# One-hot construction on VectorE split into groups of four tiles and interleaved with the ranking and selection stages of the source counting sort

A Trainium2 kernel in raw Bass, reviewed for correctness before it was run.

## The reference

~~~python
import numpy as np
import jax
import jax.numpy as jnp
def _softmax(x, axis=-1):
    return jax.nn.softmax(x, axis=axis)
def _gelu(x):
    return jax.nn.gelu(x, approximate=True)
def _silu(x):
    return jax.nn.silu(x)
def _sigmoid(x):
    return jax.nn.sigmoid(x)
def _layernorm(x, axis=-1, eps=1e-05):
    m = jnp.mean(x, axis=axis, keepdims=True)
    v = jnp.var(x, axis=axis, keepdims=True)
    return (x - m) / jnp.sqrt(v + eps)
def _scatter_add(tgt, idx, src, axis=0):
    return tgt.at[idx].add(src)
def _segment_sum(src, seg, n):
    return jax.ops.segment_sum(src, seg, n)
kernel_name = 'mk_gnn_resnorm_d4_gnn_r8_39497f'
def setup_inputs(seed: int=0):
    np.random.seed(seed)
    _w = jnp.asarray
    def _rec_inputs():
        import jax
        import jax.numpy as jnp
        _gk = jax.random.key(seed)
        x = -0.000202 + 1 * jax.random.normal(jax.random.fold_in(_gk, 1), (12500, 64), jnp.float32)
        src = jax.random.randint(jax.random.fold_in(_gk, 2), (200000,), 0, 12500, jnp.int32)
        dst = jax.random.randint(jax.random.fold_in(_gk, 3), (200000,), 0, 12500, jnp.int32)
        _o = jnp.argsort(dst, stable=True)
        src = src[_o]
        dst = dst[_o]
        edge_attr_16 = 0.000196303 + 1.00016 * jax.random.normal(jax.random.fold_in(_gk, 12), (200000, 16), jnp.float32)
        edge_attr_32 = -5.16925e-05 + 1.00005 * jax.random.normal(jax.random.fold_in(_gk, 13), (200000, 32), jnp.float32)
        edge_weight = jax.random.uniform(jax.random.fold_in(_gk, 15), (200000,), jnp.float32, 0.0, 0.999999)
        return (x, src, dst, edge_attr_16, edge_attr_32, edge_weight)
    x, src, dst, edge_attr_16, edge_attr_32, edge_weight = _rec_inputs()
    def _L0_gnn_setup():
        import jax, jax.numpy as jnp
        import numpy as np
        N_NODES = 12500
        N_EDGES = 200000
        D_FEAT = 64
        key = jax.random.key(seed)
        k1, k2, k3 = jax.random.split(key, 3)
        x = jax.random.normal(k1, (N_NODES, D_FEAT), dtype=jnp.float32)
        edge_index = jax.random.randint(k2, (2, N_EDGES), 0, N_NODES, dtype=jnp.int64)
        edge_attr = jax.random.uniform(k3, (N_EDGES,), dtype=jnp.float32)
        return {'x': x, 'edge_index': edge_index, 'edge_attr': edge_attr}
    _L0_gnn_all = _L0_gnn_setup()
    _L0_gnn_in = {k: v for k, v in _L0_gnn_all.items() if k in ()}
    del _L0_gnn_all
    def _L1_gnn_setup():
        import jax, jax.numpy as jnp
        import numpy as np
        N_NODES = 12500
        N_EDGES = 400000
        EDGE_OUT = 32
        HID = 128
        NODE_OUT = 64
        N_GRAPHS = 16
        key = jax.random.key(seed)
        ks = jax.random.split(key, 9)
        x = jax.random.normal(ks[0], (N_NODES, 64), dtype=jnp.float32)
        edge_index = jax.random.randint(ks[1], (2, N_EDGES), 0, N_NODES, dtype=jnp.int64)
        edge_attr = jax.random.normal(ks[2], (N_EDGES, EDGE_OUT), dtype=jnp.float32)
        u = jax.random.normal(ks[3], (N_GRAPHS, 1), dtype=jnp.float32)
        batch = jnp.sort(jax.random.randint(ks[4], (N_NODES,), 0, N_GRAPHS, dtype=jnp.int64))
        d_in = 3 * EDGE_OUT + 1
        W1 = jax.random.normal(ks[5], (d_in, HID), dtype=jnp.float32) / np.sqrt(d_in)
        b1 = jnp.zeros((HID,), dtype=jnp.float32)
        W2 = jax.random.normal(ks[6], (HID, NODE_OUT), dtype=jnp.float32) / np.sqrt(HID)
        b2 = jnp.zeros((NODE_OUT,), dtype=jnp.float32)
        return {'x': x, 'edge_index': edge_index, 'edge_attr': edge_attr, 'u': u, 'batch': batch, 'W1': W1, 'b1': b1, 'W2': W2, 'b2': b2}
    _L1_gnn_all = _L1_gnn_setup()
    _L1_gnn_in = {k: v for k, v in _L1_gnn_all.items() if k in ('u', 'W1', 'b1', 'W2', 'b2')}
    del _L1_gnn_all
    def _L2_gnn_setup():
        import jax, jax.numpy as jnp
        import numpy as np
        N_NODES = 12500
        def gcn_conv(x, edge_index, W, b, num_nodes):
            src = jnp.concatenate([edge_index[0], jnp.arange(num_nodes, dtype=edge_index.dtype)])
            dst = jnp.concatenate([edge_index[1], jnp.arange(num_nodes, dtype=edge_index.dtype)])
            deg = jax.ops.segment_sum(jnp.ones_like(dst, dtype=x.dtype), dst, num_segments=num_nodes)
            dinv = jnp.where(deg > 0, jax.lax.rsqrt(deg), 0.0)
            norm = dinv[src] * dinv[dst]
            h = x @ W
            msg = h[src] * norm[:, None]
            out = jax.ops.segment_sum(msg, dst, num_segments=num_nodes)
            return out + b
        key = jax.random.key(seed)
        k1, k2, k3, k4, k5, k6 = jax.random.split(key, 6)
        d_in, d_hid, d_out = (64, 64, 64)
        x = jax.random.normal(k1, (N_NODES, d_in), dtype=jnp.float32)
        edge_index = jax.random.randint(k2, (2, 125000), 0, N_NODES, dtype=jnp.int64)
        W1 = jax.random.normal(k3, (d_in, d_hid), dtype=jnp.float32) / np.sqrt(d_in)
        b1 = jnp.zeros((d_hid,), dtype=jnp.float32)
        W2 = jax.random.normal(k4, (d_hid, d_out), dtype=jnp.float32) / np.sqrt(d_hid)
        b2 = jnp.zeros((d_out,), dtype=jnp.float32)
        return {'x': x, 'edge_index': edge_index, 'W1': W1, 'b1': b1, 'W2': W2, 'b2': b2}
    _L2_gnn_all = _L2_gnn_setup()
    _L2_gnn_in = {k: v for k, v in _L2_gnn_all.items() if k in ('W1', 'b1', 'W2', 'b2')}
    del _L2_gnn_all
    def _L3_gnn_setup():
        import jax, jax.numpy as jnp
        import numpy as np
        N, E = (12500, 200000)
        IN_DIM, OUT_DIM, EDGE_DIM, H = (64, 64, 16, 4)
        HD = OUT_DIM // H
        NEG_SLOPE = 0.2
        EPS_SOFTMAX = 1e-08
        EPS_LN = 1e-05
        key = jax.random.key(seed)
        ks = jax.random.split(key, 8)
        return {'x': jax.random.normal(ks[0], (N, IN_DIM), jnp.float32), 'edge_index': jax.random.randint(ks[1], (2, E), 0, N, jnp.int64 if jax.config.jax_enable_x64 else jnp.int32), 'edge_attr': jax.random.normal(ks[2], (E, EDGE_DIM), jnp.float32), 'W_node': jax.random.normal(ks[3], (IN_DIM, OUT_DIM), jnp.float32) / np.sqrt(IN_DIM), 'W_edge': jax.random.normal(ks[4], (EDGE_DIM, H), jnp.float32) / np.sqrt(EDGE_DIM), 'attn_src': jax.random.normal(ks[5], (H, HD), jnp.float32), 'attn_dst': jax.random.normal(ks[6], (H, HD), jnp.float32), 'ln_gamma': jnp.ones((OUT_DIM,), jnp.float32), 'ln_beta': jnp.zeros((OUT_DIM,), jnp.float32)}
    _L3_gnn_all = _L3_gnn_setup()
    _L3_gnn_in = {k: v for k, v in _L3_gnn_all.items() if k in ('W_node', 'W_edge', 'attn_src', 'attn_dst', 'ln_gamma', 'ln_beta')}
    del _L3_gnn_all
    return {'x': x, 'src': src, 'dst': dst, 'edge_attr_16': edge_attr_16, 'edge_attr_32': edge_attr_32, 'edge_weight': edge_weight, 'L1_gnn_u': _L1_gnn_in['u'], 'L1_gnn_W1': _L1_gnn_in['W1'], 'L1_gnn_b1': _L1_gnn_in['b1'], 'L1_gnn_W2': _L1_gnn_in['W2'], 'L1_gnn_b2': _L1_gnn_in['b2'], 'L2_gnn_W1': _L2_gnn_in['W1'], 'L2_gnn_b1': _L2_gnn_in['b1'], 'L2_gnn_W2': _L2_gnn_in['W2'], 'L2_gnn_b2': _L2_gnn_in['b2'], 'L3_gnn_W_node': _L3_gnn_in['W_node'], 'L3_gnn_W_edge': _L3_gnn_in['W_edge'], 'L3_gnn_attn_src': _L3_gnn_in['attn_src'], 'L3_gnn_attn_dst': _L3_gnn_in['attn_dst'], 'L3_gnn_ln_gamma': _L3_gnn_in['ln_gamma'], 'L3_gnn_ln_beta': _L3_gnn_in['ln_beta']}
def reference(x, src, dst, edge_attr_16, edge_attr_32, edge_weight, L1_gnn_u, L1_gnn_W1, L1_gnn_b1, L1_gnn_W2, L1_gnn_b2, L2_gnn_W1, L2_gnn_b1, L2_gnn_W2, L2_gnn_b2, L3_gnn_W_node, L3_gnn_W_edge, L3_gnn_attn_src, L3_gnn_attn_dst, L3_gnn_ln_gamma, L3_gnn_ln_beta):
    import jax
    import jax.numpy as jnp
    def _L0_gnn_ref(x, edge_index, edge_attr):
        import jax, jax.numpy as jnp
        import numpy as np
        N_NODES = 12500
        N_EDGES = 200000
        D_FEAT = 64
        row, col = (edge_index[0], edge_index[1])
        B = jnp.exp(-edge_attr)
        msgs = B[:, None] * x[col]
        out = jax.ops.segment_sum(msgs, row, num_segments=N_NODES)
        return out
    def _L1_gnn_ref(x, edge_index, edge_attr, u, batch, W1, b1, W2, b2):
        import jax, jax.numpy as jnp
        import numpy as np
        N_NODES = 12500
        N_EDGES = 400000
        EDGE_OUT = 32
        HID = 128
        NODE_OUT = 64
        N_GRAPHS = 16
        N = x.shape[0]
        row = edge_index[0]
        seg_sum = jax.ops.segment_sum(edge_attr, row, num_segments=N)
        seg_max = jax.ops.segment_max(edge_attr, row, num_segments=N)
        cnt = jax.ops.segment_sum(jnp.ones((edge_attr.shape[0], 1), edge_attr.dtype), row, num_segments=N)
        seg_mean = seg_sum / jnp.maximum(cnt, 1.0)
        seg_max = jnp.where(cnt > 0, seg_max, 0.0)
        h = jnp.concatenate([seg_sum, seg_max, seg_mean, u[batch]], axis=1)
        h = jax.nn.relu(h @ W1 + b1)
        return h @ W2 + b2
    def _L2_gnn_ref(x, edge_index, W1, b1, W2, b2):
        import jax, jax.numpy as jnp
        import numpy as np
        N_NODES = 12500
        def gcn_conv(x, edge_index, W, b, num_nodes):
            src = jnp.concatenate([edge_index[0], jnp.arange(num_nodes, dtype=edge_index.dtype)])
            dst = jnp.concatenate([edge_index[1], jnp.arange(num_nodes, dtype=edge_index.dtype)])
            deg = jax.ops.segment_sum(jnp.ones_like(dst, dtype=x.dtype), dst, num_segments=num_nodes)
            dinv = jnp.where(deg > 0, jax.lax.rsqrt(deg), 0.0)
            norm = dinv[src] * dinv[dst]
            h = x @ W
            msg = h[src] * norm[:, None]
            out = jax.ops.segment_sum(msg, dst, num_segments=num_nodes)
            return out + b
        n = x.shape[0]
        h = jax.nn.relu(gcn_conv(x, edge_index, W1, b1, n))
        out = jax.nn.relu(gcn_conv(h, edge_index, W2, b2, n))
        return out
    def _L3_gnn_ref(x, edge_index, edge_attr, W_node, W_edge, attn_src, attn_dst, ln_gamma, ln_beta):
        import jax, jax.numpy as jnp
        import numpy as np
        N, E = (12500, 200000)
        IN_DIM, OUT_DIM, EDGE_DIM, H = (64, 64, 16, 4)
        HD = OUT_DIM // H
        NEG_SLOPE = 0.2
        EPS_SOFTMAX = 1e-08
        EPS_LN = 1e-05
        n = x.shape[0]
        src, dst = (edge_index[0], edge_index[1])
        h = (x @ W_node).reshape(n, H, HD)
        a_src_node = jnp.einsum('nhd,hd->nh', h, attn_src)
        a_dst_node = jnp.einsum('nhd,hd->nh', h, attn_dst)
        e_score = edge_attr @ W_edge
        attn = a_src_node[src] + a_dst_node[dst] + e_score
        attn = jnp.where(attn >= 0, attn, NEG_SLOPE * attn)
        attn_max = jnp.zeros((n, H), attn.dtype).at[dst].max(attn)
        attn = jnp.exp(attn - attn_max[dst])
        attn_sum = jnp.zeros((n, H), attn.dtype).at[dst].add(attn)
        attn = attn / (attn_sum[dst] + EPS_SOFTMAX)
        msg = h[src] * attn[:, :, None]
        out = jnp.zeros((n, H, HD), h.dtype).at[dst].add(msg).reshape(n, OUT_DIM)
        y = out + h.reshape(n, OUT_DIM)
        mu = jnp.mean(y, axis=-1, keepdims=True)
        var = jnp.mean((y - mu) ** 2, axis=-1, keepdims=True)
        return (y - mu) * jax.lax.rsqrt(var + EPS_LN) * ln_gamma + ln_beta
    edge_index = jnp.stack([src, dst])
    batch0 = jnp.zeros((12500,), jnp.int32)
    x = _layernorm(x + _L0_gnn_ref(x, edge_index, edge_weight), axis=-1)
    x = _layernorm(x + _L1_gnn_ref(x, edge_index, edge_attr_32, L1_gnn_u, batch0, L1_gnn_W1, L1_gnn_b1, L1_gnn_W2, L1_gnn_b2), axis=-1)
    x = _layernorm(x + _L2_gnn_ref(x, edge_index, L2_gnn_W1, L2_gnn_b1, L2_gnn_W2, L2_gnn_b2), axis=-1)
    x = _layernorm(x + _L3_gnn_ref(x, edge_index, edge_attr_16, L3_gnn_W_node, L3_gnn_W_edge, L3_gnn_attn_src, L3_gnn_attn_dst, L3_gnn_ln_gamma, L3_gnn_ln_beta), axis=-1)
    return x
_drawn_inputs = setup_inputs
def setup_inputs(seed=0):
    import zlib
    import numpy as np
    out = dict(_drawn_inputs(seed))
    spreads = {'L1_gnn_b1': (0.0, 0.1),
     'L1_gnn_b2': (0.0, 0.1),
     'L2_gnn_b1': (0.0, 0.1),
     'L2_gnn_b2': (0.0, 0.1),
     'L3_gnn_ln_gamma': (1.0, 0.2),
     'L3_gnn_ln_beta': (0.0, 0.1)}
    factors = {}
    for name, (base, spread) in spreads.items():
        noise = np.random.default_rng([zlib.crc32(name.encode()), seed]).standard_normal(out[name].shape)
        drawn = base * np.exp(spread * noise) if base else spread * noise
        out[name] = jnp.asarray(drawn.astype(out[name].dtype))
    for name, factor in factors.items():
        out[name] = (out[name] * factor).astype(out[name].dtype)
    return out
~~~

## The kernel before

This version passed the check below.

Parts that the change does not touch are left out, as marked.

~~~python
import concourse.bass as bass
from concourse import mybir
from contextlib import ExitStack
P = 128
N_NODES, N_EDGES, D = 12500, 200000, 64
KN = -(-N_NODES // P)
NP = KN * P
J = 16
Q = 4
NB = -(-N_EDGES // (P * 2 * J))
L = NB * 2 * J
R = 4
NBLK = 2 * NB
CHUNKS = tuple((c, min(c + P, L)) for c in range(0, L, P))
TURNS, REST = NBLK // R, NBLK % R
EP = P * L
E32, E16, HEADS, HID = 32, 16, 4, 128
HD = D // HEADS
LOW = 128
HIGH = NP // LOW
TW = D + E32 + 1
W01 = D + 2 * E32
W3 = D + HEADS
W3S = D + 2 * HEADS
HS = HD + 1
GT = 4
PARTS = ((0, 28), (28, 56), (56, 84), (84, KN))
PK = max(c1 - c0 for c0, c1 in PARTS)
HUGE = 3.4e38
NOWHERE = float(1 << 22)
SPAN = L // (2 * J)
HALVES = ((0, KN // 2 + 1), (KN // 2 + 1, KN))
LOOKS = (NB // 2, 5 * NB // 6)
f32, bf16, i32 = mybir.dt.float32, mybir.dt.bfloat16, mybir.dt.int32
ALU, ACT, AX = mybir.AluOpType, mybir.ActivationFunctionType, mybir.AxisListType
AT = bass.IndirectOffsetOnAxis
ADDED = {
# ... lines 38 to 44 left out
PASSES, CONVS = ("src", "c1", "c2", "at"), ("c1", "c2", "at")
ORDER = dict.fromkeys(ADDED, PASSES)
# ... lines 47 to 52 left out
DENSE = [("mlp", 0)]
# ... lines 54 to 61 left out
FIRST, FIRST_MLP, UNIT = {}, {}, {}
# ... lines 63 to 66 left out
NORM_STEPS = ("centre", "square", "var", "scale")
VAR_STEP = NORM_STEPS.index("var")
# ... lines 69 to 79 left out
class Steps:
    def __init__(self, sem, per, base=0):
        self.sem, self.per, self.base = sem, per, base
    def turn(self, i):
        self.i, self.k = i, 0
    def done(self, ins):
        ins.then_inc(self.sem, 1)
        self.k += 1
        return self.k
    def value(self, k):
        return self.i * self.per + (k + self.base)
def bc(ap, n):
    return ap.rearrange("p (a o) -> p a o", o=1).to_broadcast([ap.shape[0], ap.shape[1], n])
def bf(ap, n):
    return ap.rearrange("p (o a) -> p o a", o=1).to_broadcast([ap.shape[0], n, ap.shape[1]])
def program(nc, a, out):
    with ExitStack() as ctx:
        def sb(name, shape, dt=f32):
            return ctx.enter_context(nc.sbuf_tensor(name, shape, dt))
        def ps(name, shape):
            return ctx.enter_context(nc.psum_tensor(name, shape, f32))
        def sem(name):
            return ctx.enter_context(nc.semaphore(name))
        def dram(name, shape, dt=f32):
            return nc.dram_tensor(name, shape, dt, kind="Internal").ap()
# ... lines 105 to 227 left out
        iota_lo = early["il"].bitcast(bf16).rearrange("p (n t) -> p n t", t=Q)
        def in_groups(table):
            return table.rearrange("p (g n) t -> p g n t", g=1).to_broadcast([P, J // Q, table.shape[1], Q])
        def spread(digit, n):
            return digit.rearrange("p (g o t) -> p g o t", o=1, t=Q).to_broadcast([P, J // Q, n, Q])
        def one(onehot, k):
            return onehot[:, k // Q, :, k % Q]
        late = carve(hrows, [(f"tb{h}", J * TW) for h in range(R)])
# ... lines 236 to 257 left out
        S = {}
# ... lines 259 to 283 left out
        def _(sp):
# ... lines 285 to 293 left out
            for r in range(0, L // J):
                if r % 14 == 0:
                    sp.dma_start(rows_of(x_at_start, D)[:, r * J * D:(r + 14) * J * D]
                                 .rearrange("p (n z) -> p n z", n=14),
                                 bf(zeros, 14)).then_inc(s("zeroed"), 16)
            sp.dma_start(rows_of(adst_at_start, HEADS).rearrange("p (n z) -> p n z", n=7),
                         bf(zeros[:, 0:L * HEADS // 7], 7)).then_inc(s("zeroed"), 16)
            for g, rows_g in states.items():
                sp.dma_start(rows_g[EP:EP + 1, :], zeros[0:1, 0:rows_g.shape[1]]).then_inc(s("zero_rows"), 16)
            def col(v):
                return v.rearrange("(n o) -> n o", o=1)
# ... lines 305 to 353 left out
            for n in range(NBLK):
                h = n % 2
                if n >= 2:
                    sp.wait_ge(s("hi_t_ready"), n - 1)
                sp.dma_start(hi_in[h], to_all(hi_rows, n, HIGH)).then_inc(s(f"hi_in{h}"), 16)
                if n >= 2:
                    sp.wait_ge(s("ranked"), n - 1)
# ... lines 361 to 407 left out
            for g, w in (("c1", D), ("c2", D), ("at", W3S)):
                tw = W3 if g == "at" else D
                for p in range(len(PARTS)):
                    c0, c1 = columns(p)
                    sp.wait_ge(s("table"), upto(g, "table") + p + 1)
                    held = hrows if g == "at" else conv_rows
                    sp.dma_start(table[g].rearrange("(p k) w -> p k w", p=P)[:, c0:c1, :],
# ... lines 415 to 442 left out
        def _(pool):
# ... lines 444 to 507 left out
            for g, w in (("c1", D), ("c2", D), ("at", W3)):
                if g == "at":
                    for p in range(len(PARTS)):
                        pool.wait_ge(s("table"), upto("at", "table") + p + 1)
                        for k in range(*columns(p)):
                            pool.indirect_dma_start(out=adst_at_start, out_offset=AT(ap=start_i[:, k:k + 1], axis=0),
# ... lines 514 to 539 left out
        def turned_act(act, g, p, i):
# ... lines 541 to 543 left out
            if g == "c2":
                ins = act.activation(to, got, ACT.Relu, bias=bc1[:, 0:1])
            else:
                ins = act.activation(to, got, ACT.Copy)
            ins.then_inc(s("group_t"), 1)
        def hidden_act(act, p, i):
            n, at = groups(p)[i][1], FIRST_MLP["mlp", p] + i
# ... lines 551 to 556 left out
        def mask_spread(act, g, n):
            w = W3 if g == "at" else D
            if n >= 2:
                act.wait_ge(s("summed"), upto(g, "summed") + n - 1)
            act.activation(features(f"mask{n % 2}", w)[:, :, 1:J + 1], bf(same_dst[:, n * J:(n + 1) * J], w), ACT.Copy)\
               .then_inc(s("mask_spread"), 1)
        def rows_back(act, g, n):
# ... lines 564 to 570 left out
        def conv_act(act, g):
            act.wait_ge(s("masks_zeroed"), 1)
            for n in range(NBLK):
                r = n % R
                mask_spread(act, g, n)
# ... lines 576 to 579 left out
                if n:
                    rows_back(act, g, n - 1)
            rows_back(act, g, NBLK - 1)
        def attention_act(act):
            def edges_turned(n):
# ... lines 585 to 590 left out
            edges_turned(0)
            for n in range(NBLK):
                if n + 1 < NBLK:
                    mask_spread(act, "at", n + 1)
                    edges_turned(n + 1)
# ... lines 596 to 598 left out
                if n:
                    rows_back(act, "at", n - 1)
            rows_back(act, "at", NBLK - 1)
            act.wait_ge(s("at_chunk_args"), 1)
            act.activation(chunk_t1[0:W3S, :], chunk_t1[0:W3S, :], ACT.Exp).then_inc(s("at_chunk_exp"), 1)
# ... lines 604 to 607 left out
        def _(act):
            act.wait_ge(s("pivots_ready"), 1)
            act.dma_start(bound["dst", "start"], diag[0:HIGH, :]).then_inc(s("pivots_out"), 16)
            act.wait_ge(s("pivots_out"), 16)
            act.dma_start(pivot_no[:, :], by_node(bound["dst", "start"])).then_inc(s("pivots_in"), 16)
# ... lines 613 to 627 left out
            def snapped(n):
                act.wait_ge(s("hist_added"), n + 1)
                for q in range(J // Q):
                    ins = act.activation(snap[n % 2][:, q * Q * LOW:(q + 1) * Q * LOW], hist4[q], ACT.Copy)
                ins.then_inc(s("snap_ready"), 1)
            def hi_t_of(n):
                digit = hi_in[n % 2]
                act.wait_ge(s(f"hi_in{n % 2}"), (n // 2 + 1) * 16)
                act.activation(digit, digit, ACT.Abs, bias=rowno_h[0:HIGH, 0:1]).then_inc(s("hi_apart"), 1)
                act.wait_ge(s("hi_apart"), n + 1)
                act.activation(hi_t[n % 2], digit, ACT.Relu, bias=ones[0:HIGH, 0:1], scale=-1.0)\
                   .then_inc(s("hi_t_ready"), 1)
            snapped(0)
            hi_t_of(0)
            for n in range(NBLK):
                if n + 1 < NBLK:
                    snapped(n + 1)
                    hi_t_of(n + 1)
                if n >= R:
                    act.wait_ge(*scattered(n))
                for k in range(J):
                    t = n * J + k
                    if k % Q == 0:
                        act.wait_ge(s("v_tiles"), t + Q)
                    ins = act.activation(rows[n % R][:, k, 0:D], xb[n % 2][:, k, :], ACT.Copy, scale=decay[:, t:t + 1])
                ins.then_inc(s("scaled"), 1)
            act.wait_ge(s("degree_ready"), 1)
            act.activation(dinv[:, :], degree[:, :], ACT.Sqrt).then_inc(s("dinv_root"), 1)
# ... lines 656 to 681 left out
        def _(pe):
            def row_offsets(n):
                pe.wait_ge(s("row_totals"), n + 1)
                pe.matmul(p_small[0:HIGH, 0:1], after[0:HIGH, 0:HIGH], ends_sb[:, LOW - 1:LOW], start=True,
                          stop=True).then_inc(s("row_offsets"), 1)
            pe.wait_ge(s("consts"), 1)
            for h in range(2):
                pe.wait_ge(s("pivot_onehots"), h + 1)
                for k in range(J):
                    last = pe.matmul(hist[0], one(oh_hi[h], k), one(oh_lo[h], k), start=h + k == 0,
                                     stop=h + k == J)
            last.then_inc(s("hist_ready"), 1)
# ... lines 694 to 697 left out
            for c, (t0, t1) in enumerate(CHUNKS):
                if c >= 3:
                    pe.wait_ge(s("ids_copied"), 2 * (c - 3) + 2)
                pe.matmul(bank[1 + c % 3][0:t1 - t0, 0:P], src_f[:, t0:t1], ident[:, :], start=True, stop=True,
                          is_transpose=True).then_inc(s("ids_spread"), 1)
                pe.matmul(bank[4 + c % 3][0:t1 - t0, 0:P], digits["src", "hi"][:, t0:t1], ident_b[:, :],
                          start=True, stop=True).then_inc(s("ids_spread"), 1)
            pe.wait_ge(s("hist_read"), 1)
            pe.wait_ge(s("ids_copied"), 2 * len(CHUNKS))
            for q in range(J // Q):
                pe.matmul(hist4[q], zero_b[:, 0:HIGH], bf(zero_b[:, 0:LOW], Q), start=True, stop=False)
            def body(i):
                for h in range(2):
                    pe.wait_ge(s("onehots"), i * 2 + h + 1)
                    for k in range(J):
                        last = pe.matmul(hist[k], one(oh_hi[h], k), one(oh_lo[h], k), start=False, stop=False)
                    last.then_inc(s("onehots_used"), 1)
            turns(pe, body)
            for q in range(J // Q):
                last = pe.matmul(hist4[q], zero_b[:, 0:HIGH], bf(zero_b[:, 0:LOW], Q), start=False, stop=True)
            last.then_inc(s("hist_ready"), 1)
            row_offsets(1)
            pe.wait_ge(s("base_ready"), 1)
            for q in range(J // Q):
                last = pe.matmul(hist4[q], ident[0:HIGH, 0:HIGH], bases[:, q * Q * LOW:(q + 1) * Q * LOW], start=True,
                                 stop=True)
            last.then_inc(s("hist_added"), 1)
            for n in range(NBLK):
                h = n % 2
                pe.wait_ge(s("tile_onehots"), n + 1)
                pe.wait_ge(s("snap_ready"), n + 1)
                for k in range(J):
                    last = pe.matmul(hist[k], one(oh_hi[h], k), one(oh_lo[h], k), start=False, stop=True,
                                     skip_group_check=True)
                last.then_inc(s("hist_added"), 1)
                pe.wait_ge(s("hi_t_ready"), n + 1)
                for q in range(J // Q):
                    if n:
                        pe.wait_ge(s("selected"), (n - 1) * (J // Q) + q + 1)
                    for k in range(q * Q, (q + 1) * Q):
                        at = slice(k * P, (k + 1) * P)
                        last = pe.matmul(p_cnt[q][:, k % Q * P:(k % Q + 1) * P], hi_t[h][:, at], snap[h][:, at],
                                         start=True, stop=True)
# ... lines 741 to 764 left out
            def turn_group(g, p, i):
# ... lines 766 to 769 left out
                for t in range(n):
                    rows_in = source(g, c0 + t * (1 if g == "mlp" else 2))
                    last = pe.matmul(bank[1 + q][0:rows_in.shape[1], t * P:(t + 1) * P], rows_in, ident[:, :],
                                     start=True, stop=True, is_transpose=True)
                last.then_inc(s("turned"), 1)
            def dense(g, p):
# ... lines 776 to 778 left out
                for i in range(len(groups(p))):
# ... lines 780 to 793 left out
                    for t in range(n):
                        w_out = w.shape[1]
                        last = pe.matmul(bank[5 + at % 2][:, t * w_out:(t + 1) * w_out], turned[:, t * P:(t + 1) * P], w[:, :],
                                         start=True, stop=True)
# ... lines 798 to 817 left out
                                     start=True, stop=True, is_transpose=True)
                last.then_inc(s("edges_turned"), 1)
            pe.wait_ge(s("at_begun"), 1)
            pe.wait_ge(s("wedge_in"), 16 * (J // 2))
            for n in range(NBLK):
                turn_edges(n)
                pe.wait_ge(s("edges_t"), n + 1)
                if n >= 2:
                    pe.wait_ge(s("scores_read"), n - 1)
                for m in range(2):
                    last = pe.matmul(p_score[n % 2][:, m * J // 2 * HEADS:(m + 1) * J // 2 * HEADS],
                                     a16t[n % 2][:, m * P:(m + 1) * P], wedge[:, :], start=True, stop=True)
                last.then_inc(s("edges_scored"), 1)
            carries("at", W3S)
        @block.vector
        def _(v):
            chain = [0]
            def link(ins):
                chain[0] += 1
                ins.then_inc(s("v_chain"), 1)
                v.wait_ge(s("v_chain"), chain[0])
            def tell(name, n=1):
                v.sem_inc(s(name), n)
            v.wait_ge(s("iotas"), 3)
            link(v.tensor_copy(iota[:, :], iota_i[:, :]))
            link(v.tensor_copy(rowno[:, :], rowno_i[:, :]))
            link(v.tensor_scalar(rowno_l[:, :], rowno[:, :], float(L), None, ALU.mult))
            link(v.tensor_scalar(rowno_h[:, :], rowno[:, :], float(-LOW), None, ALU.mult))
            link(v.tensor_scalar(ident[:, :], iota[:, :], rowno[:, 0:1], None, ALU.is_equal))
            link(v.tensor_copy(ident_b[:, :], ident[:, :]))
            link(v.tensor_scalar(before[:, :], iota[:, :], rowno[:, 0:1], None, ALU.is_lt))
            link(v.tensor_scalar(after[:, :], iota[:, :], rowno[:, 0:1], None, ALU.is_gt))
            link(v.memset(ones[:, :], 1.0))
            link(v.tensor_copy(iota_lo, bc(iota[:, 0:LOW], Q)))
            link(v.tensor_scalar(iota_hi, bc(iota[:, 0:HIGH], Q), float(LOW), None, ALU.mult))
            link(v.memset(edge_ends[:, 0:1], -1.0))
            link(v.memset(zero_b[:, :], 0.0))
            link(v.tensor_copy(node_no[:, :], node_no_i[:, :]))
            link(v.memset(nend["dst"][:, KN - 1:KN], float(EP)))
            tell("consts")
            def split(o, ids, n):
                link(v.tensor_scalar(t_i[:, 0:n], ids, LOW - 1, None, ALU.bitwise_and))
                link(v.tensor_copy(digits[o, "lo"][:, 0:n], t_i[:, 0:n]))
                link(v.tensor_scalar(t_i[:, 0:n], ids, -LOW, None, ALU.bitwise_and))
                link(v.tensor_copy(digits[o, "hi"][:, 0:n], t_i[:, 0:n]))
            def onehots(o, h, at):
                v.tensor_tensor(oh_hi[h], in_groups(iota_hi), spread(digits[o, "hi"][:, at], HIGH), ALU.is_equal)
                return v.tensor_tensor(oh_lo[h], in_groups(iota_lo), spread(digits[o, "lo"][:, at], LOW), ALU.is_equal)
            v.wait_ge(s("dst_loaded"), 32)
            split("dst", dst_i[:, 1:L + 1].rearrange("p (i b) -> p i b", b=SPAN)[:, :, 0], 2 * J)
            for h in range(2):
                onehots("dst", h, slice(h * J, (h + 1) * J)).then_inc(s("pivot_onehots"), 1)
            v.wait_ge(s("src_loaded"), 16)
            split("src", src_in, L)
            for w in ("hi", "lo"):
                link(v.memset(digits["src", w][:, L:L + J], 0.0))
            link(v.memset(src_f[:, L:L + J], 0.0))
            link(v.tensor_copy(src_f[:, 0:L], src_in))
            tell("ids_ready")
            link(v.tensor_tensor(same_dst[:, :], dst_i[:, 1:L + 1], dst_i[:, 0:L], ALU.is_equal))
            def of_nodes(o):
                if o == "src":
                    link(v.tensor_tensor(has[o][:, :], nend[o][:, :], nstart[o][:, :], ALU.is_gt))
                link(v.scalar_tensor_tensor(out=tmpk[:, :], in0=nend[o][:, :], scalar=-1.0 - EP, in1=has[o][:, :],
                                            op0=ALU.add, op1=ALU.mult))
                link(v.tensor_scalar(tmpk[:, :], tmpk[:, :], float(EP), None, ALU.add))
                link(v.tensor_copy(end_i[o][:, :], tmpk[:, :]))
            def fix_index(o, continues):
                v.wait_ge(s(f"first_end_{o}"), 16)
                end, inside = fix_tmp[:, 0:1], fix_tmp[:, 1:2]
                link(v.tensor_scalar(end, first_end[o][:, :], -1.0, None, ALU.add))
                link(v.tensor_copy(fix_from[o][:, :], end))
                link(v.tensor_tensor(inside, end, rowno_l[:, :], ALU.subtract))
                link(v.tensor_scalar(inside, inside, float(L), None, ALU.is_lt))
                link(v.tensor_tensor(inside, inside, continues, ALU.mult))
                link(v.tensor_scalar(inside, inside, -NOWHERE, NOWHERE, ALU.mult, ALU.add))
                link(v.tensor_tensor(inside, inside, end, ALU.add))
                link(v.tensor_copy(fix_to[o][:, :], inside))
                tell("fix_index")
            def node_starts(m):
                c0, c1 = HALVES[m]
                v.wait_ge(s(f"near_in{m}"), 16 * (c1 - c0))
                lower, count = below[:, 0:c1 - c0, :], tmpk[:, c0:c1]
                link(v.tensor_tensor(lower, near[:, c0:c1, :], bc(node_no[:, c0:c1], SPAN), ALU.is_lt))
                link(v.tensor_reduce(count, lower, AX.X, ALU.add))
                link(v.scalar_tensor_tensor(out=nstart["dst"][:, c0:c1], in0=pivot_no[:, c0:c1], scalar=float(SPAN),
                                            in1=count, op0=ALU.mult, op1=ALU.add))
                if m == 0:
                    tell("first_starts")
                e0, e1 = max(c0 - 1, 0), c1 - 1
                link(v.tensor_copy(nend["dst"][:, e0:e1], nstart["dst"][:, e0 + 1:c1]))
                if c1 == KN:
                    v.wait_ge(s("last_ends_in"), 16)
# ... lines 911 to 923 left out
            def flags_of_dst():
                link(v.tensor_tensor(flag[:, :], dst_i[:, 1:2], dst_i[:, L:L + 1], ALU.is_equal))
                link(v.tensor_tensor(flag[:, :], flag[:, :], same_dst[:, 0:1], ALU.mult))
                v.wait_ge(s("pivots_out"), 16)
                link(v.tensor_scalar(diag[:, :], ident[:, :], flag[:, 0:1], None, ALU.mult))
                tell("flag")
                v.wait_ge(s("flagrow"), upto("dst", "flagrow") + 1)
                link(v.tensor_copy(flagrow["dst"][:, :], p_small[:, 128:256]))
            for n, o in enumerate(("dst", "src")):
                def body(i):
                    for h in range(2):
                        if later(i):
                            v.wait_ge(s("onehots_used"), i * 2 + h - 1)
                        onehots("src", h, bass.ds(blk(i, h) * J, J)).then_inc(s("onehots"), 1)
                if o == "src":
                    body(0)
                    for m, (i0, i1) in enumerate(zip((1, *LOOKS), (*LOOKS, NB))):
                        with v.Fori(i0, i1) as i:
                            body(i)
                        if m < len(HALVES):
                            node_starts(m)
                v.wait_ge(s("hist_ready"), n + 1)
                if o == "dst":
                    link(v.tensor_copy(hist_sb[:, :], hist[0]))
                else:
                    for q in range(J // Q):
                        link(v.tensor_copy(parts_sb[:, q * Q * LOW:(q + 1) * Q * LOW], hist4[q]))
                    link(v.tensor_reduce(hist_sb[:, :], parts_sb.rearrange("p (k l) -> p l k", k=J), AX.X, ALU.add))
                tell("hist_read")
                link(v.tensor_tensor_scan(ends_sb[:, :], ones[0:HIGH, 0:LOW], hist_sb[:, :], 0.0, ALU.mult, ALU.add))
                tell("row_totals")
                v.wait_ge(s("row_offsets"), n + 1)
                link(v.tensor_copy(offs_sb[:, :], p_small[0:HIGH, 0:1]))
                link(v.tensor_scalar(ends_sb[:, :], ends_sb[:, :], offs_sb[:, 0:1], None, ALU.add))
                starts = base if o == "src" else diag[0:HIGH, :]
                link(v.tensor_tensor(starts, ends_sb[:, :], hist_sb[:, :], ALU.subtract))
                if o == "dst":
                    tell("pivots_ready")
                    flags_of_dst()
                    v.wait_ge(s("pivots_in"), 16)
                    link(v.tensor_scalar(pivot_no[:, :], pivot_no[:, :], -1.0, 0.0, ALU.add, ALU.max))
                    link(v.tensor_copy(pivot_i[:, :], pivot_no[:, :]))
                    tell("pivot_index")
                    continue
                tell("bounds_ready")
                for k in range(1, J):
                    link(v.tensor_tensor(bases[:, k * LOW:(k + 1) * LOW], bases[:, (k - 1) * LOW:k * LOW],
                                         parts_sb[:, (k - 1) * LOW:k * LOW], ALU.add))
                tell("base_ready")
                v.wait_ge(s("bounds_in"), 32)
                of_nodes(o)
            def onehots_of(n):
                h, at = n % 2, slice(n * J, (n + 1) * J)
                v.tensor_tensor(oh_hi[h], in_groups(iota_hi), spread(digits["src", "hi"][:, at], HIGH), ALU.is_equal)
                v.tensor_tensor(oh_lo[h], in_groups(iota_lo), spread(digits["src", "lo"][:, at], LOW), ALU.is_equal)\
                    .then_inc(s("tile_onehots"), 1)
            v.wait_ge(s("onehots_used"), 2 * NB)
            onehots_of(0)
            v.wait_ge(s("decay_ready"), 1)
            v.wait_ge(s("first_row_in"), 16)
            def stage_a(n, q):
                h = n % 2
                for k in range(q * Q, (q + 1) * Q):
                    t = n * J + k
                    old = xb[h][:, k - 1, :] if k else xb[1 - h][:, J - 1, :] if n else first_row[:, :]
                    if t:
                        v.wait_ge(s("v_tiles"), t)
                    v.scalar_tensor_tensor(out=xb[h][:, k, :], in0=old, scalar=same_dst[:, t:t + 1],
                                           in1=xs[h][:, k, :], op0=ALU.mult, op1=ALU.add).then_inc(s("v_tiles"), 1)
                    rank = v.scalar_tensor_tensor(out=junk[t % 2], in0=ids_in[h][:, k * P:(k + 1) * P],
                                                  scalar=src_f[:, t:t + 1], in1=before[:, :],
                                                  op0=ALU.is_equal, op1=ALU.mult, accum_out=rank_blk[:, h, k:k + 1])
                if q == J // Q - 1:
                    rank.then_inc(s("ranked"), 1)
            def stage_b(n, q):
                v.wait_ge(s("counted"), n * (J // Q) + q + 1)
                h, group = n % 2, n * (J // Q) + q
                if group:
                    v.wait_ge(s("selected"), group)
                for k in range(q * Q, (q + 1) * Q):
                    chosen = v.scalar_tensor_tensor(out=junk[2 + k % Q], in0=p_cnt[q][:, k % Q * P:(k % Q + 1) * P],
                                                    scalar=1.0, in1=one(oh_lo[h], k), op0=ALU.mult, op1=ALU.mult,
                                                    accum_out=sel_blk[:, h, k:k + 1])
                chosen.then_inc(s("selected"), 1)
            def positions(n):
                h, r, at = n % 2, n % R, slice(n * J, (n + 1) * J)
                v.wait_ge(s("selected"), (n + 1) * (J // Q))
                if n >= R:
                    v.wait_ge(*scattered(n))
                v.tensor_copy(rows[r][:, :, TW - 1:TW], bc(src_f[:, at], 1))
                v.tensor_tensor(idx_blk[r][:, :], rank_blk[:, h, :], sel_blk[:, h, :], ALU.add)\
                    .then_inc(s("rows_ready"), 1)
            for n in range(NBLK + 1):
                if n < NBLK:
                    v.wait_ge(s(f"xs_in{n % 2}"), (n // 2 + 1) * 16)
                    v.wait_ge(s(f"ids_in{n % 2}"), (n // 2 + 1) * 16)
                    if n >= 2:
                        v.wait_ge(s("scaled"), n - 1)
                        v.wait_ge(s("rows_ready"), n - 1)
                for q in range(J // Q):
                    if n < NBLK:
                        stage_a(n, q)
                    if n:
                        stage_b(n - 1, q)
                if n:
                    positions(n - 1)
                if n + 1 < NBLK:
                    v.wait_ge(s("hist_added"), n + 1)
                    onehots_of(n + 1)
            v.wait_ge(s("rows_ready"), NB * 2)
            fix_index("dst", same_dst[:, 0:1])
            v.wait_ge(s("edge_ends_in"), 48)
            link(v.tensor_copy(first_src[:, :], edge_ends[:, 1:2]))
            tell("first_src")
            link(v.memset(chunk_end[:, 0:D + E32], 0.0))
            link(v.memset(chunk_end[:, D + E32:W01], -HUGE))
            c2 = Steps(s("v_src"), R * (4 + 2 * J - 1))
            WS = D + E32
            def same_src(h, before_block):
                ids, q = tb[h][:, :, TW - 1], h % 2
                return (v.tensor_tensor(mask_blk[:, q, 0:1], ids[:, 0:1], before_block, ALU.is_equal),
                        v.tensor_tensor(mask_blk[:, q, 1:J], ids[:, 1:J], ids[:, 0:J - 1], ALU.is_equal))
            def caps(h, step):
                if step == 0:
                    return v.tensor_scalar(cap_blk[:, h, :], mask_blk[:, h, :], 2.0, -1.0, ALU.mult, ALU.add)
                return v.tensor_scalar(cap_blk[:, h, :], cap_blk[:, h, :], HUGE, None, ALU.mult)
            v.wait_ge(s("tb_in0"), 16)
            for ins in same_src(0, edge_ends[:, 0:1]):
                link(ins)
            link(caps(0, 0))
            link(caps(0, 1))
            def body(i, blocks=R):
                c2.turn(i)
                for h in range(blocks):
                    q = h % 2
                    more = blocks == R or h < blocks - 1
                    if later(i) or h >= 2:
                        v.wait_ge(s(f"stored{q}"), i * (16 * R // 2) + 16 * (h // 2))
                    if later(i) or h:
                        v.wait_ge(s("state"), i * R + h)
                    for k in range(J):
                        new = st[q][:, k * W01:(k + 1) * W01]
                        if k:
                            old = st[q][:, (k - 1) * W01:k * W01]
                        elif not later(i) and h == 0:
                            old = chunk_end[:, :]
                        else:
                            old = st[1 - q][:, (J - 1) * W01:J * W01]
                        n = (h + 1) % R
                        if k == J // 2 and more:
                            v.wait_ge(s(f"tb_in{n}"), (i + (h + 1) // R) * 16 + 16)
                            for m in same_src(n, tb[h][:, J - 1, TW - 1:TW]):
                                mc = c2.done(m)
                        if k in (J // 2 + 2, J // 2 + 4) and more:
# ... lines 1078 to 1084 left out
                        if k:
                            v.wait_ge(c2.sem, c2.value(mk))
                        ins = v.scalar_tensor_tensor(out=new[:, WS:W01], in0=old[:, WS:W01],
                                                     scalar=cap_blk[:, q, k:k + 1],
                                                     in1=tb[h][:, k, D:WS], op0=ALU.min, op1=ALU.max)
                        if k < J - 1:
                            mk = c2.done(ins)
                        else:
                            ins.then_inc(s("state"), 1)
                assert blocks < R or c2.k == c2.per, (c2.k, c2.per)
            turns(v, body, NB * 2 // R)
# ... lines 1096 to 1099 left out
            chunk_ends("src", W01)
            link(v.tensor_tensor(flag[:, :], edge_ends[:, 1:2], edge_ends[:, 2:3], ALU.is_equal))
            link(v.tensor_tensor(edge_ends[:, 0:1], edge_ends[:, 0:1], edge_ends[:, 1:2], ALU.is_equal))
            link(v.tensor_tensor(flag[:, :], flag[:, :], edge_ends[:, 0:1], ALU.mult))
            fix_index("src", edge_ends[:, 0:1])
# ... lines 1105 to 1137 left out
            def every(t, p):
                c0, c1 = columns(p)
                return bf(t[:, :], c1 - c0)
            norms = [0]
            def norm_step(step, p, y3, z3):
# ... lines 1143 to 1184 left out
            def add_bias(p):
                def to_rows(c0, n, prod):
                    y0 = (c0 - columns(p)[0]) * D
                    return v.tensor_tensor(mlp_rows(p)[:, y0:y0 + n * D].rearrange("p (t c) -> p t c", c=D),
                                           prod.rearrange("p (t c) -> p t c", c=D), bf(b2[:, :], n), ALU.add)
                return to_rows
            def by_dinv(c0, n, prod):
# ... lines 1192 to 1224 left out
            for p in range(len(PARTS)):
# ... lines 1226 to 1228 left out
                if p < last:
                    from_src(p + 1)
                    if p:
                        take("c1", p - 1, by_dinv)
                        tell("table")
                else:
                    beside_takes([(after_mlp, p, step) for step in NORM_STEPS], "c1", p - 1, by_dinv)
                    tell("table")
            take("c1", last, by_dinv)
            tell("table")
            def conv(g):
                for n in range(NBLK):
                    h = n % 2
                    if n >= 2:
# ... lines 1243 to 1245 left out
                    if n:
                        v.wait_ge(s("summed"), upto(g, "summed") + n)
                        ins = v.tensor_copy(carried, features(f"sums{1 - h}", D)[:, :, J])
                    else:
                        ins = v.memset(carried, 0.0)
                    ins.then_inc(s("row_carried"), 1)
                    v.wait_ge(s("row_carried"), upto(g, "row_carried") + n + 1)
                    v.wait_ge(s("mask_spread"), upto(g, "mask_spread") + n + 1)
                    flat = slice(0, D * (J + 1))
                    v.tensor_tensor_scan(by_feature[f"sums{h}"][:, flat], by_feature[f"mask{h}"][:, flat],
                                         by_feature[f"in{h}"][:, flat], 0.0, ALU.mult, ALU.add).then_inc(s("summed"), 1)
# ... lines 1257 to 1277 left out
            for p in range(len(PARTS)):
                conv_nodes("c1", p)
                tell("rows_made")
                take("c2", p, by_dinv)
                tell("table")
            conv("c2")
            v.wait_ge(s("table_out"), upto("at", "table_out"))
            for p in range(len(PARTS)):
# ... lines 1286 to 1295 left out
                for wv, to in ((asrc_w, by_head(rows3)[:, :, :, HD]), (adst_w, part(work["adst"], p, HEADS))):
                    wv_all = wv[:, :].rearrange("p (o c d) -> p o c d", o=1, c=HEADS).to_broadcast(pr4.shape)
                    link(v.tensor_tensor(pr4, by_head(rows3)[:, :, :, 0:HD], wv_all, ALU.mult))
                    link(v.tensor_reduce(to, pr4, AX.X, ALU.add))
                tell("table")
            v.wait_ge(s("adst_in"), 16)
            v.wait_ge(s("first_adst_in"), 16)
# ... lines 1303 to 1344 left out
            for step in range(7):
                score_step(0, step)
            for n in range(NBLK):
                h, r = n % 2, n % R
                g3 = gb[r].rearrange("p (j w) -> p j w", w=W3)
                s3 = st[h][:, 0:J * W3S].rearrange("p (j w) -> p j w", w=W3S)
                ahead = n + 1 < NBLK
                if n >= 2:
                    v.wait_ge(s(f"stored{h}"), upto("at", f"stored{h}") + 16 * (n // 2))
# ... lines 1354 to 1428 left out
_NAMES = {
# ... lines 1430 to 1435 left out
def kernel(**inputs):
# ... lines 1437 to 1441 left out
    for short, name in _NAMES.items():
# ... lines 1443 to 1450 left out
        aps[short] = nc.dram_tensor(f"in_{short}", v.shape, mybir.dt.from_np(v.dtype), kind="ExternalInput").ap()
    out = nc.dram_tensor("out_x", (NP, D), f32, kind="ExternalOutput").ap()
# ... lines 1453 to 1456 left out
~~~

## The change

The one-hot rows that feed the histogram matmuls are now built one group of `Q` tiles at a time by `onehots_of_group`, instead of in two large VectorE instructions per block. In the block loop, group `q` for block n+1 is built directly after `stage_b(n - 1, q)`, the last reader of that group's slot. This spreads the work over the block and fills VectorE's wait gaps. `tile_onehots` also reaches TensorE before `positions(n - 1)` instead of after it.

~~~diff
--- before.py
+++ after.py
@@ -859,11 +859,16 @@
                 link(v.tensor_scalar(t_i[:, 0:n], ids, LOW - 1, None, ALU.bitwise_and))
                 link(v.tensor_copy(digits[o, "lo"][:, 0:n], t_i[:, 0:n]))
                 link(v.tensor_scalar(t_i[:, 0:n], ids, -LOW, None, ALU.bitwise_and))
                 link(v.tensor_copy(digits[o, "hi"][:, 0:n], t_i[:, 0:n]))
+            def onehots_of_group(h, g, hi, lo):
+                for onehot, table, digit in ((oh_hi[h], iota_hi, hi), (oh_lo[h], iota_lo, lo)):
+                    ins = v.tensor_tensor(onehot[:, g], table, bf(digit[:, g * Q:(g + 1) * Q], table.shape[1]), ALU.is_equal)
+                return ins
             def onehots(o, h, at):
-                v.tensor_tensor(oh_hi[h], in_groups(iota_hi), spread(digits[o, "hi"][:, at], HIGH), ALU.is_equal)
-                return v.tensor_tensor(oh_lo[h], in_groups(iota_lo), spread(digits[o, "lo"][:, at], LOW), ALU.is_equal)
+                for g in range(J // Q):
+                    ins = onehots_of_group(h, g, digits[o, "hi"][:, at], digits[o, "lo"][:, at])
+                return ins
             v.wait_ge(s("dst_loaded"), 32)
             split("dst", dst_i[:, 1:L + 1].rearrange("p (i b) -> p i b", b=SPAN)[:, :, 0], 2 * J)
             for h in range(2):
                 onehots("dst", h, slice(h * J, (h + 1) * J)).then_inc(s("pivot_onehots"), 1)
@@ -971,15 +976,16 @@
                                          parts_sb[:, (k - 1) * LOW:k * LOW], ALU.add))
                 tell("base_ready")
                 v.wait_ge(s("bounds_in"), 32)
                 of_nodes(o)
-            def onehots_of(n):
-                h, at = n % 2, slice(n * J, (n + 1) * J)
-                v.tensor_tensor(oh_hi[h], in_groups(iota_hi), spread(digits["src", "hi"][:, at], HIGH), ALU.is_equal)
-                v.tensor_tensor(oh_lo[h], in_groups(iota_lo), spread(digits["src", "lo"][:, at], LOW), ALU.is_equal)\
-                    .then_inc(s("tile_onehots"), 1)
+            def onehots_of(n, g):
+                at = slice(n * J, (n + 1) * J)
+                ins = onehots_of_group(n % 2, g, digits["src", "hi"][:, at], digits["src", "lo"][:, at])
+                if g == J // Q - 1:
+                    ins.then_inc(s("tile_onehots"), 1)
             v.wait_ge(s("onehots_used"), 2 * NB)
-            onehots_of(0)
+            for q in range(J // Q):
+                onehots_of(0, q)
             v.wait_ge(s("decay_ready"), 1)
             v.wait_ge(s("first_row_in"), 16)
             def stage_a(n, q):
                 h = n % 2
@@ -1024,13 +1030,14 @@
                     if n < NBLK:
                         stage_a(n, q)
                     if n:
                         stage_b(n - 1, q)
+                    if n + 1 < NBLK:
+                        if q == 0:
+                            v.wait_ge(s("hist_added"), n + 1)
+                        onehots_of(n + 1, q)
                 if n:
                     positions(n - 1)
-                if n + 1 < NBLK:
-                    v.wait_ge(s("hist_added"), n + 1)
-                    onehots_of(n + 1)
             v.wait_ge(s("rows_ready"), NB * 2)
             fix_index("dst", same_dst[:, 0:1])
             v.wait_ge(s("edge_ends_in"), 48)
             link(v.tensor_copy(first_src[:, :], edge_ends[:, 1:2]))
~~~

## The check

The check is the build for the chip, then a run in the instruction-level simulator with its race detector on. The run must end, and the outputs must be finite and agree with the reference within bounds. The ways it can end:

A. it passes
B. a data race: two accesses to the same memory (SBUF, PSUM or DRAM) that nothing orders, a PSUM bank conflict among them
C. a semaphore race: a wait that different increments can meet, or an increment or clear that is not ordered with a wait and can change what the wait sees
D. deadlock or hang: instructions wait on each other for ever, whether the build finds the cycle, the simulator stops, or the run times out
E. NaN or inf turns up in an output or on the way
F. wrong values: finite, but they differ from the reference by more than the check allows
G. a read of memory that was never written or still holds another tile's data, or an access out of bounds
H. the build refuses the kernel: no space, an operand or instruction that the hardware rules do not allow, or a check of the builder such as low-precision accumulation
I. the chip stops the program with an error

## The review, before the run

**Shapes and layouts.** `one(onehot, k)` indexes `[:, k // Q, :, k % Q]`, so `onehot[:, g]` is [P, n, Q]. The table is [P, n, Q], and `bf(digit[:, g * Q:(g + 1) * Q], n)` is also [P, n, Q] with a zero step in the middle. Column g*Q+t lands at group g, position t, as `spread` placed it. Dtypes are unchanged and a group offset is 8 bytes, so alignment holds. Inside `Fori` the digit is sliced twice, first by `bass.ds` and then statically. That adds a constant to a dynamic offset and is a small build risk. Values are the same 0/1 comparisons.

**Histogram loop and pivots.** `onehots` returns the last `oh_lo` instruction, and its increment still means both tables are complete, because VectorE completes in order. The old code relied on the same fact for `oh_hi`. There is still one `onehots` increment per half and the `onehots_used` wait is untouched. Safe.

**TensorE against the new writes.** Block n+1 uses buffer (n+1)%2, last read by TensorE in block n-1. `hist_added` counts one for the bases plus one per block, so `v.wait_ge(s("hist_added"), n + 1)` means blocks 0..n-1 are done. It stands at q == 0 before any write of the block, so it covers all four groups. Safe.

**Deadlock.** At q == 0 the loop has already passed `counted` for block n-1, which TensorE signals after that block's `hist_added`. At n = 0 the wait needs only the base matmuls, released by the earlier `base_ready`. `tile_onehots` rises once per block, on g == 3, for NBLK in total. No cycle.

**Read after write of `oh_lo`.** `stage_b(n + 1, q)` waits on `counted`, which TensorE produces after waiting on `tile_onehots` n+2. Ordered through TensorE.

**Write after read of `oh_lo`: the doubtful place.** `stage_b(n - 1, q)` reads `one(oh_lo[h], k)` with h = (n-1)%2 for the four k of group q. The next lines run `onehots_of(n + 1, q)`, and (n+1)%2 is the same h. It therefore overwrites `oh_lo[h][:, q]`, exactly the bytes just read.

With n = 2, q = 1, four `chosen` instructions read `oh_lo[1][:, 1]` and the last one raises `selected` to 2. An `oh_hi` compare follows, then the `oh_lo[1][:, 1]` write. No wait on `selected` >= 2 lies between them. The next such wait is in `stage_b(1, 2)`, after the write. `hist_added` says nothing about these VectorE reads, and it is only waited on at q == 0.

Before the change, `positions(n - 1)` waited `v.wait_ge(s("selected"), (n + 1) * (J // Q))` before `onehots_of(n + 1)`. That covered every read, and the move loses it.

Program order on one engine is all that remains. Logically the right group is overwritten after its reader, so values should be right in an in-order run. The question is whether the detector accepts program order for a write after a read.

The surrounding code suggests it does not. `v.wait_ge(s("rows_ready"), n - 1)` makes VectorE wait for its own `positions(n - 2)`, and the only hazard it covers is overwriting `rank_blk` after that read. The alternating `junk` buffers show that overlapping writes on this engine are also kept apart. No visible line leaves a VectorE read followed by a VectorE write of the same bytes without a completion wait. Against this, an in-order streaming engine would plausibly read before a later instruction writes, and a detector could model that.

**Other buffers.** `rank_blk`, `sel_blk`, `xb`, `junk` and `idx_blk` keep their waits. No PSUM bank changes hands.

Least trust: `onehots_of(n + 1, q)` directly after `stage_b(n - 1, q)`.

Chances: A 0.38, B 0.53, C 0.01, D 0.02, E 0.005, F 0.015, G 0.01, H 0.025, I 0.005.

Forecast: B

## The result

The version failed with a data race.

~~~text
RaceCondition: Single-core race (core 0)
WRITE(arena_b) without proper synchronization with prior op READ(arena_b) which is DVE instruction #945, but this WRITE is only synchronized with DVE instructions through #941.
Prior Instruction I-34825 : DVE TensorScalarPtr wait:S[counted]>=1 out=[dt.bfloat16@arena_b_set+19904:[[25088, 128], [1, 128]], dt.float32@sel_blk_set:[[32, 128], [1, 1]]] in=[dt.float32@banks_set+2048:[[4096, 128], [1, 128]], 1, dt.bfloat16@arena_b_set+1568:[[25088, 128], [4, 128]]] op0=AluOpType.mult reverse0=False op1=AluOpType.mult reverse1=False apply_transpose=False is_tensor_scalar_addr=False is_scalar_tensor_tensor=True is_tensor_tensor_scan=False negate_second_output=False 
Current Instruction I-34831 : DVE TensorTensor out=[dt.bfloat16@arena_b_set+1568:[[25088, 128], [1, 512]]] in=[dt.bfloat16@arena_a_set+2440:[[25088, 128], [1, 512]], dt.bfloat16@lo_src_set+32:[[1584, 128], [0, 128], [1, 4]]] op=AluOpType.is_equal 
~~~

## The repair

A later version passed the same check. Against the failing version:

~~~diff
--- before.py
+++ after.py
@@ -1025,24 +1025,26 @@
                     v.wait_ge(s(f"ids_in{n % 2}"), (n // 2 + 1) * 16)
                     if n >= 2:
                         v.wait_ge(s("scaled"), n - 1)
                         v.wait_ge(s("rows_ready"), n - 1)
                 for q in range(J // Q):
                     if n < NBLK:
                         stage_a(n, q)
                     if n:
                         stage_b(n - 1, q)
-                    if n + 1 < NBLK:
-                        if q == 0:
+                    if n + 1 < NBLK and q:
+                        if q == 1:
                             v.wait_ge(s("hist_added"), n + 1)
-                        onehots_of(n + 1, q)
+                        onehots_of(n + 1, q - 1)
                 if n:
                     positions(n - 1)
+                if n + 1 < NBLK:
+                    onehots_of(n + 1, J // Q - 1)
             v.wait_ge(s("rows_ready"), NB * 2)
             fix_index("dst", same_dst[:, 0:1])
             v.wait_ge(s("edge_ends_in"), 48)
             link(v.tensor_copy(first_src[:, :], edge_ends[:, 1:2]))
             tell("first_src")
             link(v.memset(chunk_end[:, 0:D + E32], 0.0))
             link(v.memset(chunk_end[:, D + E32:W01], -HUGE))
             c2 = Steps(s("v_src"), R * (4 + 2 * J - 1))
             WS = D + E32
~~~

## Why

**The fault.** The new code in the block loop runs `stage_b(n - 1, q)` and then, in the same trip of `q`, `onehots_of(n + 1, q)`.

Blocks n-1 and n+1 share a buffer. `stage_b(n - 1, q)` reads `one(oh_lo[h], k)` for the four tiles of group q with h = (n-1) % 2. `onehots_of(n + 1, q)` writes `oh_lo[(n + 1) % 2][:, q]`, which is the same memory. No wait on the completion of those reads stands between them.

**The trip in the message.** The prior instruction waits for `S[counted]>=1`. `stage_b` waits for `n * (J // Q) + q + 1`, so this is `stage_b(0, 0)`, reached at n = 1, q = 0. Its accumulator output is `sel_blk_set` with no offset, so h = 0 and k = 0. It reads `arena_b_set+1568` with step 4, which is tile 0 of group 0. The offset fits a one-hot pair with `oh_hi` first, since J × HIGH = 16 × 98 = 1568 elements, although the layout lines are left out.

The current instruction writes 512 elements (128 × 4) from that same offset. Its digits come from `lo_src_set+32`, and column 32 is the first tile of block 2. It is therefore the `oh_lo` compare of `onehots_of(2, 0)`.

**The numbers 945 and 941.** With waits left out of the count, `stage_a(1, 0)` issues two VectorE instructions for each of tiles 16 to 19, and the four selections follow. If the first selection is #945, then:
- tile 19's two instructions are #943 and #944;
- tile 18's are #941 and #942.

The last VectorE completion waited for is `v.wait_ge(s("v_tiles"), t)` at t = 19. It proves tile 18's first instruction, #941, which is exactly the bound printed. `hist_added` >= 2 and `counted` >= 1 rest only on earlier VectorE work. `selected`, which would prove the selections, is not waited on until `stage_b(0, 1)`, after the write.

At n = 0 the code writes buffer 1, which no `stage_b` has read yet, so n = 1 is the first trip that can race.

The version before was covered. `positions(n - 1)` waits for `selected` >= n × 4, and `onehots_of(n + 1)` came after it.

**The repair.** Each group is built one step later.
- `onehots_of(n + 1, q - 1)` under `and q` follows `stage_b(n - 1, q)`. That stage waits for `selected` >= (n-1) × 4 + q, which proves every selection through group q-1.
- The last group, `onehots_of(n + 1, J // Q - 1)`, stands after `positions(n - 1)` and its wait for n × 4.

At n = 1 group 0 is now written after `selected` >= 1, which is the missing proof.

This cures the fault: existing completion waits now lie between read and write, and nothing is hidden from the check. The change from `q == 0` to `q == 1` only keeps the `hist_added` wait ahead of the first write. It serves the ordering against TensorE and has no part in this race. The cost is that `tile_onehots` again comes after `positions(n - 1)`.

**Not settled.** The tool reports one pair; the later trips have the same shape but were not reported. Whether the values would have been right was not run. An explicit wait on `selected` before each group, in the failing order, should also satisfy the check (not run).

## On a chip

Nothing shown settles it, and harm looks unlikely. The Trainium skill ("VectorE: DVE Perf Modes") measures stale data for a read after a write on VectorE with no wait, and finds one intervening instruction enough to remove it; it measures no write after a read between two instructions. Here, by the code, the `oh_hi` compare stands between the last selection of the group and the `oh_lo` write, so perhaps only the checker objects.

## The review in hindsight

The review was right. The deciding step was to set `stage_b(n - 1, q)` beside `onehots_of(n + 1, q)`, see that (n-1) % 2 equals (n+1) % 2, and look for a wait on `selected` between them. It also found what had protected the old order, the wait inside `positions(n - 1)`. It then used the `rows_ready` wait to infer that this code does not lean on program order within VectorE.

Its worked example has a wrong number. At n = 2, q = 1 the stage is `stage_b(1, 1)`, so group is 1 × 4 + 1 = 5 and the increment takes `selected` to 6. The review says "raises `selected` to 2" and looks for a wait on `selected` >= 2. Taken literally, that wait had been met long before, so the argument as written proves nothing; with 6 in place of 2 it holds. The example is also not the first trip that fails: n = 1, q = 0 already pairs `stage_b(0, 0)` with `onehots_of(2, 0)`.

## What to carry to other kernels

When work is split up and moved earlier in a loop, list the waits the old position stood behind, including waits inside helper functions, and find for each buffer which of them proved its last read complete. The race detector wants that proof even when reader and writer are both on VectorE; program order between two VectorE instructions did not count for a write after a read. When interleaving in a double-buffered loop, place the refill of a slot after the next existing wait on its reader's completion semaphore, often one step later, and work the semaphore value out for that exact trip.
